# A change to a kernel

A Trainium2 kernel in raw Bass. Each change is traced through the code before it is run; then its result is given, and at the end why.

## The inputs

From the reference program:

~~~python
kernel_name = 'mk_gnn_preln_d1_gnn_r64_6fc7b8'
_drawn_inputs = setup_inputs
def setup_inputs(seed: int=0):
    np.random.seed(seed)
    _w = jnp.asarray
    def _rec_inputs():
        import jax
        import jax.numpy as jnp
        _gk = jax.random.key(seed)
        x = -0.0003713 + 1 * jax.random.normal(jax.random.fold_in(_gk, 1), (100000, 256), jnp.float32)
        src = jax.random.randint(jax.random.fold_in(_gk, 2), (25000,), 0, 100000, jnp.int32)
        dst = jax.random.randint(jax.random.fold_in(_gk, 3), (25000,), 0, 100000, jnp.int32)
        _o = jnp.argsort(dst, stable=True)
        src = src[_o]
        dst = dst[_o]
        return (x, src, dst)
    x, src, dst = _rec_inputs()
    def _L0_gnn_setup():
        import jax, jax.numpy as jnp
        import numpy as np
        N = 50000
        E = 12500
        F = 256
        H = 4
        D = 64
        HD = H * D
        key = jax.random.key(seed)
        ks = jax.random.split(key, 16)
        s = 0.05
        inp = {'feat': jax.random.normal(ks[0], (N, F), jnp.float32), 'src': jax.random.randint(ks[1], (E,), 0, N, dtype=jnp.int32), 'dst': jax.random.randint(ks[2], (E,), 0, N, dtype=jnp.int32), 'Wq': jax.random.normal(ks[3], (F, HD), jnp.float32) * s, 'bq': jnp.zeros((HD,), jnp.float32), 'Wk': jax.random.normal(ks[4], (F, HD), jnp.float32) * s, 'bk': jnp.zeros((HD,), jnp.float32), 'Wv': jax.random.normal(ks[5], (F, HD), jnp.float32) * s, 'bv': jnp.zeros((HD,), jnp.float32), 'Wskip': jax.random.normal(ks[6], (F, HD), jnp.float32) * s, 'bskip': jnp.zeros((HD,), jnp.float32), 'Wg': jax.random.normal(ks[7], (3 * HD, 1), jnp.float32) * s, 'bg': jnp.zeros((1,), jnp.float32), 'ln_scale': jnp.ones((HD,), jnp.float32), 'ln_bias': jnp.zeros((HD,), jnp.float32), 'prelu_alpha': jnp.asarray(0.25, jnp.float32)}
        return inp
    _L0_gnn_all = _L0_gnn_setup()
    _L0_gnn_in = {k: v for k, v in _L0_gnn_all.items() if k in ('Wq', 'bq', 'Wk', 'bk', 'Wv', 'bv', 'Wskip', 'bskip', 'Wg', 'bg', 'ln_scale', 'ln_bias', 'prelu_alpha')}
    del _L0_gnn_all
    return {'x': x, 'src': src, 'dst': dst, 'L0_gnn_Wq': _L0_gnn_in['Wq'], 'L0_gnn_bq': _L0_gnn_in['bq'], 'L0_gnn_Wk': _L0_gnn_in['Wk'], 'L0_gnn_bk': _L0_gnn_in['bk'], 'L0_gnn_Wv': _L0_gnn_in['Wv'], 'L0_gnn_bv': _L0_gnn_in['bv'], 'L0_gnn_Wskip': _L0_gnn_in['Wskip'], 'L0_gnn_bskip': _L0_gnn_in['bskip'], 'L0_gnn_Wg': _L0_gnn_in['Wg'], 'L0_gnn_bg': _L0_gnn_in['bg'], 'L0_gnn_ln_scale': _L0_gnn_in['ln_scale'], 'L0_gnn_ln_bias': _L0_gnn_in['ln_bias'], 'L0_gnn_prelu_alpha': _L0_gnn_in['prelu_alpha']}
def setup_inputs(seed=0):
    import zlib
    import numpy as np
    out = dict(_drawn_inputs(seed))
    spreads = {'L0_gnn_bq': (0.0, 0.8),
     'L0_gnn_bk': (0.0, 0.8),
     'L0_gnn_bv': (0.0, 0.273),
     'L0_gnn_bskip': (0.0, 0.1),
     'L0_gnn_ln_scale': (1.0, 0.2),
     'L0_gnn_ln_bias': (0.0, 0.1)}
    factors = {'L0_gnn_Wq': 8.0, 'L0_gnn_Wk': 8.0}
    for name, (base, spread) in spreads.items():
        noise = np.random.default_rng([zlib.crc32(name.encode()), seed]).standard_normal(out[name].shape)
        drawn = base * np.exp(spread * noise) if base else spread * noise
        out[name] = jnp.asarray(drawn.astype(out[name].dtype))
    for name, factor in factors.items():
        out[name] = (out[name] * factor).astype(out[name].dtype)
    return out
~~~

## The kernel

This version passes the check below. Parts that the changes do not touch are left out, as marked.

~~~python
import concourse.bass as bass
from concourse import mybir
from contextlib import ExitStack
def gnn_layer(nc, x, src, dst, w_q, b_q, w_k, b_k, w_v, b_v, w_skip, b_skip, w_gate, b_gate,
              ln_scale, ln_bias, prelu_alpha, out):
    fp32 = mybir.dt.float32
    bf16 = mybir.dt.bfloat16
    i32 = mybir.dt.int32
    ALU = mybir.AluOpType
    ACT = mybir.ActivationFunctionType
    AX = mybir.AxisListType
    P = 128
    N, F = x.shape
    C = F // P
    EPS = 1e-5
    R = 4
    ROWS = P * R
    BLOCKS = -(-N // ROWS)
    XS = 8
    US = 4
    AHEAD = 5
    FIRST_SLOT = BLOCKS % XS
    MAIN = (BLOCKS - 1 - AHEAD) // XS
    E = src.shape[0]
    H = 4
    D = F // H
    V = D + 2
    T = -(-E // P)
    G = -(-T // R)
    TP = G * R
    HALF = TP // 2
    SCORE_SCALE = float(D) ** -0.5
    BIG = 1e30
    SKIP_ROW = float(1 << 20)
    META = 2 * R + R * H
    EU = 8
    EMAIN = (G - 2) // EU
    WB = dict(q=0, k=F, v=2 * F, s=2 * F + H * (D + 1), d=2 * F + H * (D + 1) + F + 1)
    BW = WB['d'] + F + 1
    def block_rows(tensor, k, j=None):
        if isinstance(k, int) and k == BLOCKS - 1:
            return tensor[N - ROWS:N, :].rearrange("(p r) f -> p (r f)", r=R)
        blocks = tensor[0:(BLOCKS - 1) * ROWS, :].rearrange("(n p r) f -> n p (r f)", p=P, r=R)
        if isinstance(k, int):
            return blocks[k, :, :]
        return blocks[bass.ds(k, 1), :, :].rearrange("n p m -> p (n m)")
    ctx = ExitStack()
    with ctx:
        def sb(name, shape, dt=fp32):
            return ctx.enter_context(nc.sbuf_tensor(name, shape, dt))
        def ps(name, shape, dt=fp32):
            return ctx.enter_context(nc.psum_tensor(name, shape, dt))
        def sem(name):
            return ctx.enter_context(nc.semaphore(name))
# ... lines 55 to 80 left out
        eps4 = sb("eps4", [P, 2 * R])
        xt = sb("xt", [P, XS, R * F])
# ... lines 83 to 119 left out
        vals = sb("vals", [P, R, H * V])
# ... lines 121 to 125 left out
        eexp = sb("eexp", [P, 2, R])
        egt = sb("egt", [P, R])
        omg = sb("omg", [P, R])
        coef = sb("coef", [P, R * H])
        mix = wy[:, 0, :, 0:F]
        mixn = wy[:, 1, :, 0:F]
        mbias = sb("mbias", [P, R])
        mstats = sb("mstats", [P, R, 6])
        mmv = sb("mmv", [P, R, 2])
        mrstd = sb("mrstd", [P, R])
        xstats = sb("xstats", [P, 2, R, 6])
        xmv = sb("xmv", [P, 2, R, 2])
        xrstd = sb("xrstd", [P, 2, R])
        pool_mark = sb("pool_mark", [P, 2, EU])
        wait_mark = sb("wait_mark", [P, 1])
        sq_scr = sb("sq_scr", [P, R, F])
        ssq = sb("ssq", [P, 2, R])
        egate = sb("egate", [P, 2, R])
        root_eps = sb("root_eps", [P, 1])
        xbias = sb("xbias", [P, 2, R])
        gate2 = sb("gate2", [P, 2, R])
        yscale = sb("yscale", [P, 2, R])
        hT_ps = ps("hT_ps", [P, 2, 512])
        y_ps = ps("y_ps", [P, R, 512])
        agg_ps = ps("agg_ps", [P, 512])
        carry_ps = ps("carry_ps", [P, 512])
        ehT_ps = hT_ps[:, 0, :]
        qk_ps = y_ps[:, 0, :]
# ... lines 154 to 157 left out
        eqT_ps = hT_ps[0:R * H, 1, P:2 * P]
        tmax_ps = hT_ps[:, 1, 2 * P:3 * P]
        cmax_ps = hT_ps[:, 1, 3 * P:3 * P + H]
        loaded = sem("weights_loaded")
        ident_ready = sem("ident_ready")
        setup_step = sem("setup_step")
        setup_done = sem("setup_done")
        x_loaded = [sem(f"x_loaded{s}") for s in range(XS)]
        u_stored = [sem(f"u_stored{s}") for s in range(US)]
        xstats_ready = sem("xstats_ready")
        xmv_ready = sem("xmv_ready")
        xvar_ready = sem("xvar_ready")
        xrstd_ready = sem("xrstd_ready")
        xbias_ready = sem("xbias_ready")
        e_xbias_ready = sem("e_xbias_ready")
        xn_ready = sem("xn_ready")
        hTps_ready = sem("hTps_ready")
        hT_ready = sem("hT_ready")
        y_ready = sem("y_ready")
        ysq_ready = sem("ysq_ready")
        egate_ready = sem("egate_ready")
        yscaled = sem("yscaled")
        gstep = sem("gstep")
        yscale_ready = sem("yscale_ready")
        u_ready = sem("u_ready")
# ... lines 183 to 185 left out
        NLOAD = 9 + 4 * C
# ... lines 187 to 240 left out
        LOOP_TURN = [None]
        def steady(engine, step, first, last):
            for k in range(first, XS):
                step(k, k)
            with engine.Fori(1, MAIN) as i:
                LOOP_TURN[0] = i
                for j in range(XS):
                    step(i * XS + j, j)
            for k in range(MAIN * XS, last):
                step(k, k % XS)
        def live(k, shift):
            return not isinstance(k, int) or 0 <= k + shift < BLOCKS
        def turns(k, j, n, shift):
            if isinstance(k, int):
                return (k + shift) // n
            return LOOP_TURN[0] * (XS // n) + (j + shift) // n
        @block.sync
        def _(sp):
            for k in range(2):
                sp.dma_start(xt[:, k, :], block_rows(x, k)).then_inc(x_loaded[k], 16)
            sp.dma_start(gate_rows[:, :, :], w_gate.rearrange("(o a f) c -> o (a f c)", o=1, a=3).to_broadcast([P, 3 * F])).then_inc(loaded, 16)
            for c in range(C):
                for w_sb, w in ((wskip_sb[:, c, 0:F], w_skip), (wq_sb[:, c, :], w_q), (wk_sb[:, c, :], w_k)):
                    sp.dma_start(w_sb, w[c * P:(c + 1) * P, :]).then_inc(loaded, 16)
                sp.dma_start(wv_sb[:, c, :, 0:D], w_v[c * P:(c + 1) * P, :].rearrange("p (h d) -> p h d", h=H)).then_inc(loaded, 16)
            for row, vec, n in ((bskip_bc, b_skip, F), (bq_bc, b_q, F), (bk_bc, b_k, F), (bv_bc, b_v, F), (lns_bc, ln_scale, F), (lnb_bc, ln_bias, F),
                                (alpha_bc, prelu_alpha, 1), (bgate_bc, b_gate, 1)):
                sp.dma_start(row[:, 0:n], vec.rearrange("(o f) -> o f", o=1).to_broadcast([P, n])).then_inc(loaded, 16)
            def step(k, j):
                if live(k, AHEAD):
                    if not isinstance(k, int) or k + AHEAD >= XS:
                        sp.wait_ge(pos_ready, k + AHEAD - XS + 1)
                    s = (j + AHEAD) % XS
                    sp.dma_start(xt[:, s, :], block_rows(x, k + AHEAD)).then_inc(x_loaded[s], 16)
                if live(k, -3):
                    sp.wait_ge(row_ready, k - 2)
                    if isinstance(k, int) and k - 3 == BLOCKS - 1:
                        for s in range(US):
                            sp.wait_ge(u_stored[s], 16 * ((BLOCKS - 1) // US + (s < (BLOCKS - 1) % US)))
                    s = (j - 3) % US
                    sp.dma_start(block_rows(out, k - 3), ut[:, s, :]).then_inc(u_stored[s], 16)
            sp.wait_ge(table_step, 1)
            full = E // (2 * P)
            for n, (vec, shift) in enumerate(((src, 0), (dst, 0), (dst, 1))):
                left = E - full * 2 * P - shift
                sp.dma_start(nat_i[0:full, n, :], vec[shift:shift + full * 2 * P].rearrange("(p m) -> p m", p=full)).then_inc(edges_loaded, 16)
                sp.dma_start(nat_i[full:full + 1, n, 0:left],
                             vec[full * 2 * P + shift:E].rearrange("(p m) -> p m", p=1)).then_inc(edges_loaded, 16)
            for k in range(2, AHEAD):
                sp.dma_start(xt[:, k, :], block_rows(x, k)).then_inc(x_loaded[k], 16)
            steady(sp, step, 0, BLOCKS + 3)
            for s in range(US):
                sp.wait_ge(u_stored[s], 16 * (BLOCKS // US + (s < BLOCKS % US)))
            sp.sem_inc(dense_written, 1)
        def e_steady(engine, step, first, last):
            for g in range(first, EU):
                step(g, g)
            with engine.Fori(1, EMAIN) as i:
                LOOP_TURN[0] = i
                for j in range(EU):
                    step(i * EU + j, j)
            for g in range(EMAIN * EU, last):
                step(g, g % EU)
        def e_live(g, shift):
            return not isinstance(g, int) or 0 <= g + shift < G
        def e_past(g, shift):
            return not isinstance(g, int) or g + shift >= 0
        def e_turns(g, j, n, shift):
            if isinstance(g, int):
                return (g + shift) // n
            return LOOP_TURN[0] * (EU // n) + (j + shift) // n
        @block.gpsimd
        def _(pool):
            nc.gpsimd.memset(ones3[:, :], 1.0).then_inc(ident_ready, 1)
            nc.gpsimd.memset(nhalf[:, :], -0.5).then_inc(ident_ready, 1)
            nc.gpsimd.memset(root_eps[:, :], EPS ** 0.5).then_inc(ident_ready, 1)
            nc.gpsimd.memset(one4[:, :], 1.0).then_inc(ident_ready, 1)
            nc.gpsimd.memset(eps4[:, :], EPS).then_inc(ident_ready, 1)
            nc.gpsimd.memset(ident[:, :], 0.0).then_inc(ident_ready, 1)
            nc.gpsimd.memset(last_row[:, :], 0.0).then_inc(ident_ready, 1)
            nc.gpsimd.memset(nat_i[:, 0, :], 0).then_inc(ident_ready, 1)
            nc.gpsimd.memset(nat_i[:, 1, :], N).then_inc(ident_ready, 1)
            nc.gpsimd.memset(nat_i[:, 2, :], N + 1).then_inc(ident_ready, 1)
            pool.wait_ge(ident_ready, 10)
            nc.gpsimd.affine_select(out=ident[:, :], in_=ident[:, :], compare_op=ALU.not_equal, fill=1.0, base=0,
                                    pattern=[[-1, P]], channel_multiplier=1).then_inc(ident_ready, 1)
            nc.gpsimd.affine_select(out=last_row[:, :], in_=last_row[:, :], compare_op=ALU.not_equal, fill=1.0, base=-(P - 1),
                                    pattern=[[0, P]], channel_multiplier=1).then_inc(ident_ready, 1)
            pool.wait_ge(ident_ready, 12)
            nc.gpsimd.memset(key_cols[:, 0:1], -1.0).then_inc(table_step, 1)
            last_node = pool.to_reg(N - 1)
            def x_rstd(k, b):
                if not isinstance(k, int) or k >= 2:
                    pool.wait_ge(xn_ready, k - 1)
                pool.wait_ge(xmv_ready, k + 1)
                nc.gpsimd.tensor_tensor(xrstd[:, b, :], xmv[:, b, :, 1], eps4[:, 0:R], ALU.add).then_inc(xvar_ready, 1)
                pool.wait_ge(xvar_ready, k + 1)
                nc.gpsimd.tensor_tensor(xrstd[:, b, :], xrstd[:, b, :], nhalf[:, 0:R], ALU.pow).then_inc(xrstd_ready, 1)
            def y_scale(k, b):
                pool.wait_ge(egate_ready, 2 * k + 2)
                nc.gpsimd.tensor_tensor(yscale[:, b, :], gate2[:, b, :], ssq[:, b, :], ALU.add).then_inc(gstep, 1)
                pool.wait_ge(gstep, k + 1)
                nc.gpsimd.tensor_tensor(yscale[:, b, :], yscale[:, b, :], nhalf[:, 0:R], ALU.pow).then_inc(yscale_ready, 1)
            def step(k, j):
                if live(k, -1):
                    y_scale(k - 1, (j - 1) % 2)
                if live(k, 3):
                    x_rstd(k + 3, (j + 1) % 2)
                if isinstance(k, int) and k == BLOCKS - 4:
                    gather_first(0, 0)
                if isinstance(k, int) and k == BLOCKS - 3:
                    gather_tiles(0, 0, R // 2, R)
                if isinstance(k, int) and k == BLOCKS - 2:
                    gather_first(1, 1)
                if isinstance(k, int) and k == BLOCKS - 1:
                    gather_tiles(1, 1, R // 2, R)
            def gather_first(g, j):
                if e_past(g, -EU):
                    pool.wait_ge(scattered[j % US], 16 * R * (e_turns(g, j, US, -EU) + 1))
                pool.wait_ge(table_ready, 1)
                if isinstance(g, int):
                    nc.gpsimd.tensor_copy(idx_b[:, j % EU, :], rows_idx[:, g, :]).then_inc(e_idx_ready, 1)
                else:
                    nc.gpsimd.tensor_copy(idx_b[:, j % EU, :], rows_idx[:, bass.ds(g, 1), :].rearrange("p a b -> p (a b)")).then_inc(e_idx_ready, 1)
                pool.wait_ge(e_idx_ready, g + 1)
                if e_past(g, -2):
                    pool.wait_ge(e_xn_ready, R * (g - 1))
                if e_past(g, -XS):
                    pool.wait_ge(e_prelu_ready, g - XS + 1)
                else:
                    pool.wait_ge(pos_ready, BLOCKS - XS + g + 1)
                nc.gpsimd.tensor_tensor(pool_mark[:, 0, j % EU:j % EU + 1], one4[:, 0:1], one4[:, 0:1], ALU.add)
                gather_tiles(g, j, 0, R // 2)
            def gather_tiles(g, j, first, last):
                for r in range(first, last):
                    nc.gpsimd.indirect_dma_start(
                        out=xsrc[:, j % 2, r * F:(r + 1) * F], out_offset=None, in_=x[:, :],
                        in_offset=bass.IndirectOffsetOnAxis(ap=idx_b[:, j % EU, r:r + 1], axis=0),
                        bounds_check=last_node, oob_is_err=True).then_inc(src_loaded[j % 2], 16)
                    nc.gpsimd.indirect_dma_start(
                        out=xt[:, (j + FIRST_SLOT) % XS, r * F:(r + 1) * F], out_offset=None, in_=x[:, :],
                        in_offset=bass.IndirectOffsetOnAxis(ap=idx_b[:, j % EU, R + r:R + r + 1], axis=0),
                        bounds_check=last_node, oob_is_err=True).then_inc(dst_loaded[j % XS], 16)
            def edge_rstd(g, b):
                pool.wait_ge(e_mv_ready, g + 1)
                nc.gpsimd.tensor_tensor(erstd[:, b, :], emv[:, b, :, 1], eps4[:, :], ALU.add).then_inc(e_rstep, 1)
                pool.wait_ge(e_rstep, g + 1)
                nc.gpsimd.tensor_tensor(erstd[:, b, :], erstd[:, b, :], nhalf[:, :], ALU.pow).then_inc(e_rstd_ready, 1)
            x_rstd(0, 0)
            x_rstd(1, 1)
            x_rstd(2, 0)
            steady(pool, step, 0, BLOCKS + 2)
            def e_step(g, j):
# ... lines 394 to 399 left out
                if e_live(g, -3):
                    pool.wait_ge(e_mmv_ready, g - 2)
                    nc.gpsimd.tensor_tensor(mrstd[:, :], mmv[:, :, 1], eps4[:, 0:R], ALU.add).then_inc(e_mrstep, 1)
                    pool.wait_ge(e_mrstep, g - 2)
                    nc.gpsimd.tensor_tensor(mrstd[:, :], mrstd[:, :], nhalf[:, 0:R], ALU.pow).then_inc(e_mrstd_ready, 1)
                if e_live(g, -4):
                    s = (j - 4) % US
                    if isinstance(g, int) and g == 4:
                        pool.wait_ge(dense_written, 1)
                    pool.wait_ge(e_row_ready, g - 3)
                    nc.gpsimd.tensor_tensor(pool_mark[:, 1, j % EU:j % EU + 1], one4[:, 0:1], one4[:, 0:1], ALU.add)
                    for r in range(R):
# ... lines 412 to 417 left out
            for s in range(US):
                pool.wait_ge(scattered[s], 16 * R * (G // US + (s < G % US)))
        @block.vector
        def _(dve):
            setup_count = [0]
            def chain(ins):
                setup_count[0] += 1
                ins.then_inc(setup_step, 1)
                dve.wait_ge(setup_step, setup_count[0])
            def x_stats(k, j):
                b = j % 2
                dve.wait_ge(x_loaded[j % XS], 16 * (turns(k, j, XS, 0) + 1))
                for r in range(R):
                    last = nc.vector.bn_stats(xstats[:, b, r, :], xt[:, j % XS, r * F:(r + 1) * F])
                last.then_inc(xstats_ready, 1)
                dve.wait_ge(xstats_ready, k + 1)
                nc.vector.memset(wait_mark[:, :], 0.0)
                for r in range(R):
                    last = nc.vector.bn_aggr(xmv[:, b, r, :], xstats[:, b, r, :])
                last.then_inc(xmv_ready, 1)
            def x_bias(k, j):
                b = j % 2
                dve.wait_ge(xrstd_ready, k + 1)
                if not isinstance(k, int) or k >= 2:
                    dve.wait_ge(xn_ready, k - 1)
                nc.vector.scalar_tensor_tensor(out=xbias[:, b, :], in0=xmv[:, b, :, 0], scalar=-1.0, in1=xrstd[:, b, :],
                                               op0=ALU.mult, op1=ALU.mult).then_inc(xbias_ready, 1)
            def edge_stats(g, j):
                b = j % 2
                dve.wait_ge(src_loaded[j % 2], 16 * R * (e_turns(g, j, 2, 0) + 1))
                dve.wait_ge(dst_loaded[j % XS], 16 * R * (e_turns(g, j, XS, 0) + 1))
                for r in range(R):
                    nc.vector.bn_stats(estats[:, b, r, :], xsrc[:, j % 2, r * F:(r + 1) * F])
# ... lines 451 to 458 left out
            def edge_bias(g, j):
                b = j % 2
                dve.wait_ge(e_rstd_ready, g + 1)
                nc.vector.scalar_tensor_tensor(out=ebias[:, b, :], in0=emv[:, b, :, 0], scalar=-1.0, in1=erstd[:, b, :],
                                               op0=ALU.mult, op1=ALU.mult).then_inc(e_xbias_ready, 1)
            def step(k, j):
                if live(k, 3):
                    x_stats(k + 3, j + 3)
                if live(k, 0):
                    for half in range(2):
                        dve.wait_ge(ysq_ready, 4 * k + 2 * half + 2)
                        sl = slice(2 * half, 2 * half + 2)
                        nc.vector.tensor_tensor(wy[:, j % 2, sl, :], y_ps[:, sl, 0:F + 1],
                                                lns_bc[:, None, :].to_broadcast([P, 2, F + 1]), ALU.mult).then_inc(yscaled, 1)
                if live(k, 3):
                    x_bias(k + 3, j + 3)
                if live(k, -3):
                    s = (j - 3) % US
                    dve.wait_ge(neg_ready, k - 2)
                    dve.wait_ge(pos_ready, k - 2)
                    nc.vector.scalar_tensor_tensor(out=ut[:, s, :], in0=neg[:, (j - 3) % 2, :], scalar=negalpha_bc[:, 0:1],
                                                   in1=pos[:, (j - 3) % 2, :], op0=ALU.mult, op1=ALU.add).then_inc(row_ready, 1)
                if live(k, -1):
                    s = (j - 1) % US
                    dve.wait_ge(yscale_ready, k)
                    dve.wait_ge(yscaled, 2 * k)
                    if not isinstance(k, int) or k - 1 >= US:
                        dve.wait_ge(u_stored[s], 16 * turns(k, j, US, -1))
                    for r in range(R):
                        last = nc.vector.scalar_tensor_tensor(out=ut[:, s, r * F:(r + 1) * F], in0=wy[:, (j - 1) % 2, r, 0:F],
                                                              scalar=yscale[:, (j - 1) % 2, r:r + 1], in1=lnb_bc[:, :],
                                                              op0=ALU.mult, op1=ALU.add)
                    last.then_inc(u_ready, 1)
                    dve.wait_ge(u_ready, k)
                    nc.vector.scalar_tensor_tensor(out=pos[:, (j - 1) % 2, :], in0=ut[:, s, :], scalar=0.0,
                                                   in1=xt[:, (j - 1) % XS, :], op0=ALU.max, op1=ALU.add).then_inc(pos_ready, 1)
                if isinstance(k, int) and k == BLOCKS:
                    edge_stats(0, 0)
                if isinstance(k, int) and k == BLOCKS + 1:
                    edge_bias(0, 0)
            def split_bias(lo, hi):
# ... lines 500 to 502 left out
                chain(nc.vector.tensor_tensor(left, row, part[:, 0, :], ALU.subtract))
                chain(nc.vector.tensor_copy(part[:, 1, :], left))
                chain(nc.vector.tensor_tensor(left, left, part[:, 1, :], ALU.subtract))
                chain(nc.vector.tensor_copy(part[:, 2, :], left))
                chain(nc.vector.tensor_scalar(sel, part[:, 0, :], ident[0:3, 0:1], None, ALU.mult))
                chain(nc.vector.scalar_tensor_tensor(out=sel, in0=part[:, 1, :], scalar=ident[0:3, 1:2],
                                                     in1=sel, op0=ALU.mult, op1=ALU.add))
                nc.vector.scalar_tensor_tensor(out=bias3[:, lo:hi], in0=part[:, 2, :], scalar=ident[0:3, 2:3],
                                               in1=sel, op0=ALU.mult, op1=ALU.add).then_inc(setup_done, 1)
            x_stats(0, 0)
            x_stats(1, 1)
            dve.wait_ge(loaded, 16 * NLOAD)
            dve.wait_ge(ident_ready, 12)
            chain(nc.vector.memset(lns_bc[:, F:F + 1], 1.0))
            chain(nc.vector.tensor_tensor(g13_bc[:, :], gate_rows[:, 0, :], gate_rows[:, 2, :], ALU.add))
            chain(nc.vector.tensor_tensor(g23_bc[:, :], gate_rows[:, 1, :], gate_rows[:, 2, :], ALU.subtract))
            for c in range(C):
                chain(nc.vector.reduce_sum(wmean[:, c:c + 1], wskip_sb[:, c, 0:F], AX.X))
                chain(nc.vector.tensor_scalar(wmean[:, c:c + 1], wmean[:, c:c + 1], 1.0 / F, None, ALU.mult))
                chain(nc.vector.tensor_scalar(wd_sb[:, c, 0:F], wskip_sb[:, c, 0:F], wmean[:, c:c + 1], None, ALU.subtract))
                chain(nc.vector.tensor_tensor_reduce(out=setup_scr[:, :], in0=wskip_sb[:, c, 0:F], in1=g13_bc[:, :], scale=1.0,
                                                     scalar=0.0, op0=ALU.mult, op1=ALU.add, accum_out=wd_sb[:, c, F:F + 1]))
            chain(nc.vector.reduce_sum(wmean[:, C:C + 1], bskip_bc[:, :], AX.X))
            chain(nc.vector.tensor_scalar(wmean[:, C:C + 1], wmean[:, C:C + 1], 1.0 / F, None, ALU.mult))
            bd = WB['d']
# ... lines 528 to 542 left out
            SRC, DST, DSTROW, OUTROW, EQNEXT = range(5)
# ... lines 544 to 566 left out
            def column(n, h):
                return (agg_ps, carry_ps)[h][:, n * HALF:(n + 1) * HALF]
# ... lines 569 to 584 left out
            chain(nc.vector.tensor_tensor(meta[:, :, R:2 * R], key_g, last_key, ALU.not_equal))
            nc.vector.tensor_scalar(meta[:, :, R:2 * R], meta[:, :, R:2 * R], -BIG, None, ALU.mult).then_inc(table_ready, 1)
            dve.wait_ge(table_ready, 1)
            steady(dve, step, 0, BLOCKS + 3)
            def edge_meta(g, j):
                rows = meta[:, g, :] if isinstance(g, int) else meta[:, bass.ds(g, 1), :].rearrange("p a b -> p (a b)")
                nc.vector.tensor_copy(meta_b[:, j % 2, :], rows).then_inc(e_meta_ready, 1)
            def edge_score(g, j):
                dve.wait_ge(e_qk_copied, R * g + R)
                if e_past(g, -1):
                    dve.wait_ge(e_scoreT_ready, g)
                q, k = qk_ring[:, j % 2, :, 0:F], qk_ring[:, j % 2, :, F:2 * F]
                nc.vector.tensor_tensor(q, q, k, ALU.mult).then_inc(e_prod_ready, 1)
                dve.wait_ge(e_prod_ready, g + 1)
                nc.vector.tensor_reduce(score[:, j % 2, :].rearrange("p (r h) -> p r h", h=H), q.rearrange("p r (h d) -> p r h d", h=H),
                                        AX.X, ALU.add).then_inc(e_score_ready, 1)
            def edge_scan(g, j):
                dve.wait_ge(e_scoreT_ready, g + 1)
                nc.vector.tensor_scalar(seg_mask[:, 1:P + 1], eqT_ps, 1.0, BIG, ALU.subtract, ALU.mult).then_inc(e_scan, 1)
                dve.wait_ge(e_scan, 2 * g + 1)
                nc.vector.tensor_tensor_scan(run_max[:, :], seg_mask[:, 0:P], scoreT_ps, -BIG, ALU.add, ALU.max).then_inc(e_scan, 1)
                dve.wait_ge(e_scan, 2 * g + 2)
                nc.vector.tensor_tensor_scan(seg_maxT[0:R * H, ::-1], seg_mask[:, P:0:-1], run_max[:, ::-1], -BIG,
                                             ALU.add, ALU.max).then_inc(e_tmax_ready, 1)
            def edge_tile_max(g, j):
                dve.wait_ge(e_tmax_ps_ready, g + 1)
                nc.vector.tensor_copy(tile_max[:, :], tmax_ps[:, 0:R * H]).then_inc(e_tmax_ready, 1)
            def edge_same(g, j):
                dve.wait_ge(e_keyrow_ready, g + 1)
                nc.vector.tensor_tensor(same[:, j % 2, :].rearrange("p (r e) -> p r e", r=R),
                                        keyrow_ps.rearrange("p (r e) -> p r e", r=R),
                                        meta_b[:, j % 2, 0:R].unsqueeze(2).to_broadcast([P, R, P]), ALU.is_equal).then_inc(e_same_ready, 1)
            def edge_max(g, j, r):
                dve.wait_ge(e_cmax_ps_ready, R * g + r + 1)
                if r == 0:
                    dve.wait_ge(e_tmax_ready, 2 * g + 2)
                nc.vector.tensor_tensor(carry_max[:, r, :], cmax_ps, meta_b[:, j % 2, R + r:R + r + 1].to_broadcast([P, H]), ALU.add).then_inc(e_cmax_ready, 1)
                dve.wait_ge(e_cmax_ready, R * g + r + 1)
                nc.vector.tensor_tensor(maxes[:, j % 2, r, :], tile_max[:, r * H:(r + 1) * H], carry_max[:, r, :],
                                        ALU.max).then_inc(e_max_ready, 1)
            def edge_exponents(g, j):
                if e_past(g, -1):
                    dve.wait_ge(e_aw_ready, g)
                dve.wait_ge(e_max_ready, R * g + R)
                m = maxes[:, j % 2, :, :].rearrange("p r h -> p (r h)")
                nc.vector.tensor_tensor(expo[:, 0, :], score[:, j % 2, :], m, ALU.subtract)
                nc.vector.tensor_tensor(expo[:, 1, :], carry_max[:, :, :].rearrange("p r h -> p (r h)"), m,
                                        ALU.subtract).then_inc(e_expo_ready, 1)
            def edge_values(g, j):
                dve.wait_ge(e_aw_ready, g + 1)
                dve.wait_ge(e_vsk_copied, 2 * (R * g + R))
                if e_past(g, -1):
                    dve.wait_ge(e_agg_ps_ready, R * g)
                nc.vector.tensor_tensor(vals[:, :, :].rearrange("p r (h v) -> p (r h) v", h=H), v_ring[:, j % 4, :, :],
                                        aw[:, j % 2, 0, :].unsqueeze(2).to_broadcast([P, R * H, V]), ALU.mult).then_inc(e_vals_ready, 1)
            def edge_aggregate(g, j, r):
                dve.wait_ge(e_agg_ps_ready, R * g + r + 1)
                dve.wait_ge(e_carried, R * g + r + 1)
                nc.vector.tensor_tensor(state[:, j % 2, r, :], agg_ps[:, 0:H * V], carried[:, :], ALU.add).then_inc(e_state_ready, 1)
# ... lines 644 to 677 left out
            def edge_mix_stats(g, j):
                dve.wait_ge(e_mix, 4 * g + 3)
                for r in range(R):
                    last = nc.vector.bn_stats(mstats[:, r, :], mix[:, r, :])
                last.then_inc(e_mix, 1)
                dve.wait_ge(e_mix, 4 * g + 4)
                nc.vector.memset(wait_mark[:, :], 0.0)
                for r in range(R):
                    last = nc.vector.bn_aggr(mmv[:, r, :], mstats[:, r, :])
                last.then_inc(e_mmv_ready, 1)
            def edge_mix_bias(g, j):
                dve.wait_ge(e_mrstd_ready, g + 1)
                nc.vector.scalar_tensor_tensor(out=mbias[:, :], in0=mmv[:, :, 0], scalar=-1.0, in1=mrstd[:, :],
                                               op0=ALU.mult, op1=ALU.mult).then_inc(e_mbias_ready, 1)
            def edge_ln_scale(g, j):
                dve.wait_ge(e_mixn_ready, g + 1)
                nc.vector.tensor_tensor(mixn, mixn, lns_bc[:, None, 0:F].to_broadcast([P, R, F]), ALU.mult).then_inc(e_u0, 1)
            def edge_ln_bias(g, j):
                s = j % US
                dve.wait_ge(e_u0, g + 1)
                if isinstance(g, int) and g == 0:
                    dve.wait_ge(dense_written, 1)
                if e_past(g, -US):
                    dve.wait_ge(scattered[s], 16 * R * e_turns(g, j, US, 0))
                nc.vector.tensor_tensor(ut[:, s, :].rearrange("p (r f) -> p r f", r=R), mixn,
                                        lnb_bc[:, None, :].to_broadcast([P, R, F]), ALU.add).then_inc(e_u_ready, 1)
            def edge_positive(g, j):
                s = j % US
                dve.wait_ge(e_u_ready, g + 1)
                nc.vector.scalar_tensor_tensor(out=pos[:, j % 2, :], in0=ut[:, s, :], scalar=0.0,
                                               in1=xt[:, (j + FIRST_SLOT) % XS, :], op0=ALU.max, op1=ALU.add).then_inc(e_prelu_ready, 1)
            def edge_row(g, j):
                dve.wait_ge(e_relu_ready, g + 1)
                dve.wait_ge(e_prelu_ready, g + 1)
                nc.vector.scalar_tensor_tensor(out=ut[:, j % US, :], in0=neg[:, j % 2, :], scalar=negalpha_bc[:, 0:1],
                                               in1=pos[:, j % 2, :], op0=ALU.mult, op1=ALU.add).then_inc(e_row_ready, 1)
            def e_step(g, j):
                if e_live(g, -1):
# ... lines 716 to 754 left out
                if e_live(g, -4):
                    edge_row(g - 4, j - 4)
                if e_live(g, -2):
                    edge_aggregate(g - 2, j - 2, 3)
                if e_live(g, -1):
                    edge_max(g - 1, j - 1, 3)
                    edge_exponents(g - 1, j - 1)
                if e_live(g, -3):
                    edge_mix_bias(g - 3, j - 3)
            e_steady(dve, e_step, 0, G + 4)
        @block.scalar
        def _(act):
            act.wait_ge(ident_ready, 12)
            def x_norm(k, j):
                b = j % 2
                act.wait_ge(xbias_ready, k + 1)
                if not isinstance(k, int) or k >= 2:
                    act.wait_ge(hTps_ready, 2 * (k - 1))
                for r in range(R):
                    last = nc.scalar.activation(xn[:, b, r * F:(r + 1) * F], xt[:, j % XS, r * F:(r + 1) * F], ACT.Identity,
                                                bias=xbias[:, b, r:r + 1], scale=xrstd[:, b, r:r + 1])
                last.then_inc(xn_ready, 1)
            def relu_transposed(k, b):
                if not isinstance(k, int) or k >= 2:
                    act.wait_ge(y_ready, 2 * (k - 1))
                for half in range(2):
                    act.wait_ge(hTps_ready, 2 * k + half + 1)
                    nc.scalar.activation(hT[:, b, half * 512:(half + 1) * 512], hT_ps[:, half, :], ACT.Relu).then_inc(hT_ready, 1)
            def step(k, j):
                if live(k, -1):
                    b = (j - 1) % 2
                    act.wait_ge(yscaled, 2 * k)
                    nc.scalar.activation(egate[:, b, :], wy[:, b, :, F], ACT.Exp, scale=-1.0).then_inc(egate_ready, 1)
                    act.wait_ge(egate_ready, 2 * k - 1)
                    nc.scalar.activation(gate2[:, b, :], egate[:, b, :], ACT.Square, scale=EPS ** 0.5,
                                         bias=root_eps[:, 0:1]).then_inc(egate_ready, 1)
                if live(k, 1):
                    relu_transposed(k + 1, (j + 1) % 2)
                if live(k, 2):
                    x_norm(k + 2, j + 2)
                if live(k, 0):
                    for r in range(R):
                        if r == 0 and (not isinstance(k, int) or k >= 2):
                            act.wait_ge(gstep, k - 1)
                        if r % 2 == 0:
                            act.wait_ge(y_ready, 2 * k + r // 2 + 1)
                        nc.scalar.activation(sq_scr[:, r, :], y_ps[:, r, 0:F], ACT.Square, scale=F ** -0.5,
                                             accum_out=ssq[:, j % 2, r:r + 1]).then_inc(ysq_ready, 1)
                if live(k, -2):
                    act.wait_ge(u_ready, k - 1)
                    if not isinstance(k, int) or k >= 4:
                        act.wait_ge(row_ready, k - 3)
                    nc.scalar.activation(neg[:, j % 2, :], ut[:, (j - 2) % US, :], ACT.Relu, scale=-1.0).then_inc(neg_ready, 1)
            x_norm(0, 0)
            x_norm(1, 1)
            relu_transposed(0, 0)
            steady(act, step, 0, BLOCKS + 2)
            def edge_norm(g, j, r):
                b = j % 2
                act.wait_ge(e_xbias_ready, g + 1)
                if e_past(g, -1):
                    act.wait_ge(e_hTps_ready, R * (g - 1) + r + 1)
                for side, rows in enumerate((xsrc[:, j % 2, :], xt[:, (j + FIRST_SLOT) % XS, :])):
                    c = side * R + r
                    last = nc.scalar.activation(xn[:, side, r * F:(r + 1) * F], rows[:, r * F:(r + 1) * F], ACT.Identity,
                                                bias=ebias[:, b, c:c + 1], scale=erstd[:, b, c:c + 1])
                last.then_inc(e_xn_ready, 1)
            def edge_relu(t, b):
                act.wait_ge(e_hTps_ready, t + 1)
                nc.scalar.activation(hT[:, b, 0:512], ehT_ps, ACT.Relu).then_inc(e_hT_ready, 1)
            def rescale_carried(g, j, r):
                act.wait_ge(e_agg_ps_ready, R * g + r + 1)
                act.wait_ge(e_aw_ready, g + 1)
                for h in range(H):
                    last = nc.scalar.activation(carried[:, h * V:(h + 1) * V], carry_ps[:, h * V:(h + 1) * V], ACT.Copy,
                                                scale=aw[:, j % 2, 1, r * H + h:r * H + h + 1])
                last.then_inc(e_carried, 1)
            def e_step(g, j):
                for r in range(R):
# ... lines 834 to 851 left out
                        nc.scalar.copy(sk_ring[:, j % 4, r, :], sk_ps).then_inc(e_vsk_copied, 1)
                    if r in (1, 2) and e_live(g, -2):
                        rescale_carried(g - 2, j - 2, r - 1)
                    if r == 0 and e_live(g, -2):
                        act.wait_ge(e_expo_ready, g - 1)
                        nc.scalar.activation(aw[:, j % 2, :, :], expo[:, :, :], ACT.Exp, scale=SCORE_SCALE).then_inc(e_aw_ready, 1)
                    if r == 0 and e_live(g, -3):
                        act.wait_ge(e_logit_ready, g - 2)
                        nc.scalar.activation(eexp[:, (j - 3) % 2, :], logit[:, :], ACT.Exp, scale=-1.0).then_inc(e_eexp_ready, 1)
                    if r == 2 and e_live(g, 1):
                        edge_norm(g + 1, j + 1, 0)
                        edge_norm(g + 1, j + 1, 1)
                        edge_norm(g + 1, j + 1, 2)
                    if r == 2 and e_live(g, -4):
                        act.wait_ge(e_u_ready, g - 3)
                        if e_past(g, -6):
                            act.wait_ge(e_row_ready, g - 5)
                        u = ut[:, (j - 4) % US, :]
                        nc.scalar.activation(neg[:, j % 2, :], u, ACT.Relu, scale=-1.0).then_inc(e_relu_ready, 1)
                    if r == 3 and e_live(g, 1):
                        edge_norm(g + 1, j + 1, 3)
                    if r == 1 and e_live(g, -4):
                        act.wait_ge(e_mbias_ready, g - 3)
                        if e_past(g, -5):
                            act.wait_ge(e_u_ready, g - 4)
                        for q in range(R):
                            last = nc.scalar.activation(mixn[:, q, :], mix[:, q, :], ACT.Identity,
                                                        bias=mbias[:, q:q + 1], scale=mrstd[:, q:q + 1])
                        last.then_inc(e_mixn_ready, 1)
                    if r == 3 and e_live(g, -2):
                        rescale_carried(g - 2, j - 2, 3)
            for r in range(R):
                edge_norm(0, 0, r)
            edge_relu(0, 0)
            e_steady(act, e_step, 0, G + 4)
        @block.tensor
        def _(pe):
            pe.wait_ge(ident_ready, 12)
            def transposes(k, b):
                pe.wait_ge(xn_ready, k + 1)
                for half in range(2):
                    if not isinstance(k, int) or k >= 1:
                        pe.wait_ge(hT_ready, 2 * (k - 1) + half + 1)
                    for q in range(4):
                        c = 4 * half + q
                        last = nc.tensor.transpose(hT_ps[:, half, q * P:(q + 1) * P], xn[:, b, c * P:(c + 1) * P], ident[:, :])
                    last.then_inc(hTps_ready, 1)
            def project(k, b):
                for r in range(R):
                    if r % 2 == 0:
                        pe.wait_ge(hT_ready, 2 * k + r // 2 + 1)
                        if not isinstance(k, int) or k >= 1:
                            pe.wait_ge(yscaled, 2 * (k - 1) + r // 2 + 1)
                    nc.tensor.matmul(y_ps[:, r, 0:F + 1], ones3[:, :], bias3[:, WB["d"]:WB["d"] + F + 1], start=True, stop=False)
                    for c in range(C):
# ... lines 907 to 910 left out
            def step(k, j):
                if live(k, 1):
                    transposes(k + 1, (j + 1) % 2)
                if live(k, 0):
                    project(k, j % 2)
            transposes(0, 0)
            pe.wait_ge(table_step, 2)
            for h in range(2):
                for n in range(5):
                    last = nc.tensor.transpose((agg_ps, carry_ps)[h][:, n * HALF:(n + 1) * HALF], nat_f[:, n, h * P:(h + 1) * P],
                                               ident[0:HALF, 0:HALF])
            last.then_inc(table_ps_ready, 1)
            pe.wait_ge(setup_done, 1)
            step(0, 0)
            pe.wait_ge(table_step, 3)
            nc.tensor.matmul(agg_ps[:, 0:TP], last_row[:, :], key_cols[:, 0:TP], start=True, stop=True).then_inc(table_ps_ready, 1)
            steady(pe, step, 1, BLOCKS)
            pe.wait_ge(setup_done, 2)
            pe.wait_ge(yscaled, 2 * BLOCKS)
            def edge_transposes(g, r):
                t = g * R + r
                pe.wait_ge(e_xn_ready, t + 1)
                if e_past(g, -1) or r >= 1:
                    pe.wait_ge(e_hT_ready, t)
                for side in range(2):
                    for c in range(C):
# ... lines 937 to 939 left out
            def project_edges(out_ps, side, r, weights, at, n):
                nc.tensor.matmul(out_ps, ones3[:, :], bias3[:, at:at + n], start=True, stop=False)
                for c in range(C):
                    last = nc.tensor.matmul(out_ps, hT[:, r % 2, (side * C + c) * P:(side * C + c + 1) * P], weights[c],
                                            start=False, stop=(c == C - 1))
                return last
            def score_rows(g, j):
                pe.wait_ge(e_score_ready, g + 1)
                pe.wait_ge(e_meta_ready, g + 1)
                if e_past(g, -1):
                    pe.wait_ge(e_max_ready, R * g)
                nc.tensor.transpose(scoreT_ps, score[:, j % 2, :], ident[:, :])
                nc.tensor.transpose(eqT_ps, meta_b[:, j % 2, 2 * R:META], ident[:, :]).then_inc(e_scoreT_ready, 1)
            def tile_maxima(g, j):
                pe.wait_ge(e_tmax_ready, 2 * g + 1)
                carried_max(g, j, 0)
                nc.tensor.transpose(tmax_ps, seg_maxT[:, :], ident[:, :]).then_inc(e_tmax_ps_ready, 1)
                if e_past(g, -1):
                    pe.wait_ge(e_same_ready, g)
                for r in range(R):
                    last = nc.tensor.transpose(keyrow_ps[:, r * P:(r + 1) * P], meta_b[:, j % 2, r:r + 1].to_broadcast([P, P]), ident[:, :])
                last.then_inc(e_keyrow_ready, 1)
            def carried_max(g, j, r):
                if e_past(g, -1) or r >= 1:
                    pe.wait_ge(e_max_ready, R * g + r)
                prev = maxes[:, (j - (r == 0)) % 2, (r - 1) % R, :]
                nc.tensor.matmul(cmax_ps, last_row[:, :], prev, start=True, stop=True).then_inc(e_cmax_ps_ready, 1)
            def aggregate(g, j, r):
                pe.wait_ge(e_vals_ready, g + 1)
                pe.wait_ge(e_same_ready, g + 1)
                if e_past(g, -1) or r >= 1:
                    pe.wait_ge(e_state_ready, R * g + r)
                nc.tensor.matmul(agg_ps[:, 0:H * V], same[:, j % 2, r * P:(r + 1) * P], vals[:, r, :], start=True, stop=True)
                prev = state[:, (j - (r == 0)) % 2, (r - 1) % R, :]
                nc.tensor.matmul(carry_ps[:, 0:H * V], last_row[:, :], prev, start=True, stop=True).then_inc(e_agg_ps_ready, 1)
            def e_step(g, j):
                for r in range(R):
                    t = g * R + r
                    if e_live(g, 0):
                        pe.wait_ge(e_hT_ready, t + 1)
                        if e_past(g, -1) or r >= 1:
                            pe.wait_ge(e_qk_copied, t)
                        project_edges(qk_ps[:, 0:F], 0, r, [wq_sb[:, c, :] for c in range(C)], WB['q'], F)
                        project_edges(qk_ps[:, F:2 * F], 1, r, [wk_sb[:, c, :] for c in range(C)], WB['k'], F).then_inc(e_qk_ps_ready, 1)
# ... lines 984 to 1009 left out
_NAMES = ['x', 'src', 'dst', 'L0_gnn_Wq', 'L0_gnn_bq', 'L0_gnn_Wk', 'L0_gnn_bk', 'L0_gnn_Wv', 'L0_gnn_bv',
          'L0_gnn_Wskip', 'L0_gnn_bskip', 'L0_gnn_Wg', 'L0_gnn_bg', 'L0_gnn_ln_scale', 'L0_gnn_ln_bias',
          'L0_gnn_prelu_alpha']
def kernel(**inputs):
# ... lines 1014 to 1018 left out
    for name in _NAMES:
# ... lines 1020 to 1023 left out
        args.append(nc.dram_tensor(f"in_{name}", a.shape, mybir.dt.from_np(a.dtype), kind="ExternalInput").ap())
    shape = inputs['x'].shape
    args.append(nc.dram_tensor("out_rows", shape, mybir.dt.float32, kind="ExternalOutput").ap())
# ... lines 1027 to 1030 left out
~~~

## The check

Each version is built for the chip and then run in the instruction-level simulator with its race detector on. The run must end, and the outputs must be finite and agree with the reference within bounds. A version can fail by a data race, a semaphore race, a deadlock, NaN or inf, wrong values, a read of memory that it has not written, or a refusal by the build. The simulator fills memory that was never written with NaN and refuses most reads of bytes that still belong to an earlier tile.

## Change 1, to the kernel above

~~~diff
--- before.py
+++ after.py
@@ -135,6 +135,7 @@
         mrstd = sb("mrstd", [P, R])
         xstats = sb("xstats", [P, 2, R, 6])
         xmv = sb("xmv", [P, 2, R, 2])
+        var_scale = sb("var_scale", [P, R])
         xrstd = sb("xrstd", [P, 2, R])
         pool_mark = sb("pool_mark", [P, 2, EU])
         wait_mark = sb("wait_mark", [P, 1])
@@ -167,6 +168,7 @@
         xstats_ready = sem("xstats_ready")
         xmv_ready = sem("xmv_ready")
         xvar_ready = sem("xvar_ready")
+        xrow_ready = sem("xrow_ready")
         xrstd_ready = sem("xrstd_ready")
         xbias_ready = sem("xbias_ready")
         e_xbias_ready = sem("e_xbias_ready")
@@ -313,6 +315,8 @@
         def _(pool):
             nc.gpsimd.memset(ones3[:, :], 1.0).then_inc(ident_ready, 1)
             nc.gpsimd.memset(nhalf[:, :], -0.5).then_inc(ident_ready, 1)
+            nc.gpsimd.memset(var_scale[:, 0:R - 1], 1.0).then_inc(ident_ready, 1)
+            nc.gpsimd.memset(var_scale[:, R - 1:R], 1.0 / F).then_inc(ident_ready, 1)
             nc.gpsimd.memset(root_eps[:, :], EPS ** 0.5).then_inc(ident_ready, 1)
             nc.gpsimd.memset(one4[:, :], 1.0).then_inc(ident_ready, 1)
             nc.gpsimd.memset(eps4[:, :], EPS).then_inc(ident_ready, 1)
@@ -321,20 +325,23 @@
             nc.gpsimd.memset(nat_i[:, 0, :], 0).then_inc(ident_ready, 1)
             nc.gpsimd.memset(nat_i[:, 1, :], N).then_inc(ident_ready, 1)
             nc.gpsimd.memset(nat_i[:, 2, :], N + 1).then_inc(ident_ready, 1)
-            pool.wait_ge(ident_ready, 10)
+            pool.wait_ge(ident_ready, 12)
             nc.gpsimd.affine_select(out=ident[:, :], in_=ident[:, :], compare_op=ALU.not_equal, fill=1.0, base=0,
                                     pattern=[[-1, P]], channel_multiplier=1).then_inc(ident_ready, 1)
             nc.gpsimd.affine_select(out=last_row[:, :], in_=last_row[:, :], compare_op=ALU.not_equal, fill=1.0, base=-(P - 1),
                                     pattern=[[0, P]], channel_multiplier=1).then_inc(ident_ready, 1)
-            pool.wait_ge(ident_ready, 12)
+            pool.wait_ge(ident_ready, 14)
             nc.gpsimd.memset(key_cols[:, 0:1], -1.0).then_inc(table_step, 1)
             last_node = pool.to_reg(N - 1)
             def x_rstd(k, b):
                 if not isinstance(k, int) or k >= 2:
                     pool.wait_ge(xn_ready, k - 1)
                 pool.wait_ge(xmv_ready, k + 1)
-                nc.gpsimd.tensor_tensor(xrstd[:, b, :], xmv[:, b, :, 1], eps4[:, 0:R], ALU.add).then_inc(xvar_ready, 1)
-                pool.wait_ge(xvar_ready, k + 1)
+                pool.wait_ge(xrow_ready, 2 * k + 2)
+                nc.gpsimd.tensor_tensor(xrstd[:, b, :], xmv[:, b, :, 1], var_scale[:, :], ALU.mult).then_inc(xvar_ready, 1)
+                pool.wait_ge(xvar_ready, 2 * k + 1)
+                nc.gpsimd.tensor_tensor(xrstd[:, b, :], xrstd[:, b, :], eps4[:, 0:R], ALU.add).then_inc(xvar_ready, 1)
+                pool.wait_ge(xvar_ready, 2 * k + 2)
                 nc.gpsimd.tensor_tensor(xrstd[:, b, :], xrstd[:, b, :], nhalf[:, 0:R], ALU.pow).then_inc(xrstd_ready, 1)
             def y_scale(k, b):
                 pool.wait_ge(egate_ready, 2 * k + 2)
@@ -427,12 +434,12 @@
             def x_stats(k, j):
                 b = j % 2
                 dve.wait_ge(x_loaded[j % XS], 16 * (turns(k, j, XS, 0) + 1))
-                for r in range(R):
+                for r in range(R - 1):
                     last = nc.vector.bn_stats(xstats[:, b, r, :], xt[:, j % XS, r * F:(r + 1) * F])
                 last.then_inc(xstats_ready, 1)
                 dve.wait_ge(xstats_ready, k + 1)
                 nc.vector.memset(wait_mark[:, :], 0.0)
-                for r in range(R):
+                for r in range(R - 1):
                     last = nc.vector.bn_aggr(xmv[:, b, r, :], xstats[:, b, r, :])
                 last.then_inc(xmv_ready, 1)
             def x_bias(k, j):
@@ -512,7 +519,7 @@
             x_stats(0, 0)
             x_stats(1, 1)
             dve.wait_ge(loaded, 16 * NLOAD)
-            dve.wait_ge(ident_ready, 12)
+            dve.wait_ge(ident_ready, 14)
             chain(nc.vector.memset(lns_bc[:, F:F + 1], 1.0))
             chain(nc.vector.tensor_tensor(g13_bc[:, :], gate_rows[:, 0, :], gate_rows[:, 2, :], ALU.add))
             chain(nc.vector.tensor_tensor(g23_bc[:, :], gate_rows[:, 1, :], gate_rows[:, 2, :], ALU.subtract))
@@ -764,7 +771,7 @@
             e_steady(dve, e_step, 0, G + 4)
         @block.scalar
         def _(act):
-            act.wait_ge(ident_ready, 12)
+            act.wait_ge(ident_ready, 14)
             def x_norm(k, j):
                 b = j % 2
                 act.wait_ge(xbias_ready, k + 1)
@@ -774,6 +781,14 @@
                     last = nc.scalar.activation(xn[:, b, r * F:(r + 1) * F], xt[:, j % XS, r * F:(r + 1) * F], ACT.Identity,
                                                 bias=xbias[:, b, r:r + 1], scale=xrstd[:, b, r:r + 1])
                 last.then_inc(xn_ready, 1)
+            def row_stats(k, j):
+                b, row = j % 2, xt[:, j % XS, (R - 1) * F:R * F]
+                act.wait_ge(x_loaded[j % XS], 16 * (turns(k, j, XS, 0) + 1))
+                nc.scalar.activation(vals[:, 2 * b, 0:F], row, ACT.Identity, scale=1.0 / F,
+                                     accum_out=xmv[:, b, R - 1, 0:1]).then_inc(xrow_ready, 1)
+                act.wait_ge(xrow_ready, 2 * k + 1)
+                nc.scalar.activation(vals[:, 2 * b + 1, 0:F], row, ACT.Square, scale=-1.0, bias=xmv[:, b, R - 1, 0:1],
+                                     accum_out=xmv[:, b, R - 1, 1:2]).then_inc(xrow_ready, 1)
             def relu_transposed(k, b):
                 if not isinstance(k, int) or k >= 2:
                     act.wait_ge(y_ready, 2 * (k - 1))
@@ -781,6 +796,8 @@
                     act.wait_ge(hTps_ready, 2 * k + half + 1)
                     nc.scalar.activation(hT[:, b, half * 512:(half + 1) * 512], hT_ps[:, half, :], ACT.Relu).then_inc(hT_ready, 1)
             def step(k, j):
+                if live(k, 3):
+                    row_stats(k + 3, j + 3)
                 if live(k, -1):
                     b = (j - 1) % 2
                     act.wait_ge(yscaled, 2 * k)
@@ -805,7 +822,10 @@
                     if not isinstance(k, int) or k >= 4:
                         act.wait_ge(row_ready, k - 3)
                     nc.scalar.activation(neg[:, j % 2, :], ut[:, (j - 2) % US, :], ACT.Relu, scale=-1.0).then_inc(neg_ready, 1)
+            row_stats(0, 0)
+            row_stats(1, 1)
             x_norm(0, 0)
+            row_stats(2, 2)
             x_norm(1, 1)
             relu_transposed(0, 0)
             steady(act, step, 0, BLOCKS + 2)
@@ -861,7 +881,6 @@
                     if r == 2 and e_live(g, 1):
                         edge_norm(g + 1, j + 1, 0)
                         edge_norm(g + 1, j + 1, 1)
-                        edge_norm(g + 1, j + 1, 2)
                     if r == 2 and e_live(g, -4):
                         act.wait_ge(e_u_ready, g - 3)
                         if e_past(g, -6):
@@ -869,6 +888,7 @@
                         u = ut[:, (j - 4) % US, :]
                         nc.scalar.activation(neg[:, j % 2, :], u, ACT.Relu, scale=-1.0).then_inc(e_relu_ready, 1)
                     if r == 3 and e_live(g, 1):
+                        edge_norm(g + 1, j + 1, 2)
                         edge_norm(g + 1, j + 1, 3)
                     if r == 1 and e_live(g, -4):
                         act.wait_ge(e_mbias_ready, g - 3)
@@ -886,7 +906,7 @@
             e_steady(act, e_step, 0, G + 4)
         @block.tensor
         def _(pe):
-            pe.wait_ge(ident_ready, 12)
+            pe.wait_ge(ident_ready, 14)
             def transposes(k, b):
                 pe.wait_ge(xn_ready, k + 1)
                 for half in range(2):
~~~

### Trace

1. The hunks, in order.
 - New SBUF tensor `var_scale` `[P, R]`.
 - New semaphore `xrow_ready`.
 - Two new Pool memsets fill `var_scale`, each adding one to `ident_ready`.
 - Pool waits on `ident_ready` move 10→12 and 12→14. `x_rstd` gains a wait on `xrow_ready` and a multiply by `var_scale`, so `xvar_ready` gets two increments per block.
 - `x_stats` on DVE covers rows 0 to 2 only.
 - DVE, ACT and PE waits on `ident_ready` become 14.
 - New ACT `row_stats` reads `xt` and writes `vals` slices and `xmv[:, b, 3, 0:2]`.
 - `row_stats` is called at the head of ACT `step` for k + 3, and three times in the prologue.
 - `edge_norm(g + 1, j + 1, 2)` moves from r == 2 to r == 3.

2. `ident_ready` count. The memsets are ones3, nhalf, two for var_scale, root_eps, one4, eps4, ident, last_row and three for nat_i. That is 12, matching `pool.wait_ge(ident_ready, 12)`. Two affine_selects make 14, matching all four later waits. Pool itself waits for 14 before `x_rstd`, so `var_scale` is complete before it is read.

3. Arithmetic. With F = 256, Identity with `scale=1.0 / F` sums to the mean. Square with scale -1 and bias mean gives (mean - x)^2, and its accumulator holds 256 times the variance. `var_scale` is 1 for rows 0..2, where bn_aggr already gives the variance, and 1/256 for row 3. EPS is then added and the power -0.5 taken. `x_bias` reads the means of all four rows in column 0. The values match what bn_aggr would give, up to fp32 rounding.

4. Is the accumulator read stale as the bias of the next ACT instruction? The Trainium skill's VectorE page says a ScalarE accumulator output used by the next op without a semaphore is stale. Here `act.wait_ge(xrow_ready, 2 * k + 1)` stands between them. For k = 0 it waits 1; for k = 1 it waits 3 after two earlier increments; for k = 100 it waits 201. Only ACT increments this semaphore, and each value needs exactly the increments issued so far. Pool waits 2, 4, ..., 392 for k = 195, so both columns of row 3 have landed.

5. Who still reads `xmv[:, b, 3, :]` when `row_stats(k + 3)` overwrites it? The same b belongs to block k + 1. The readers are Pool's multiply, DVE's `x_bias(k + 1)` and ACT's own Square in `row_stats(k + 1)`, which takes column 0 as its bias. ACT in step k - 1 ran `x_norm(k + 1)`, which waits `xbias_ready` at k + 2. That increment follows `x_bias(k + 1)`, which waited on `xrstd_ready`, which followed Pool's read.
 - In the prologue, `row_stats(2, 2)` reuses b = 0 after `x_norm(0, 0)` waited 1.
 - `row_stats(3)` in step 0 reuses b = 1 after `x_norm(1, 1)` waited 2.
 - The `x_norm(0, 0)` placed between `row_stats(1, 1)` and `row_stats(2, 2)` is what orders that first reuse.

6. Could DVE and ACT touch the same `xmv` bytes? DVE writes r = 0..2 and ACT writes r = 3, so the bytes are disjoint. DVE reads row 3 in `x_bias` only after `xrstd_ready`, which follows Pool's `xrow_ready` wait. No direct DVE wait is needed, because the chain passes through Pool's two `xvar_ready` stages.

7. `xvar_ready`: block k uses 2k + 1 after the multiply and 2k + 2 after the add. For k = 0 these are 1 and 2; for k = 3 they are 7 and 8. Every in-place pass over `xrstd` waits for the previous one. The first write into `xrstd[:, b]` still follows `xn_ready` at k - 1, so `x_norm(k - 2)` has finished reading it. No other printed line waits on `xvar_ready`.

8. `xt` slots. `row_stats(k, j)` waits `16 * (turns(k, j, XS, 0) + 1)`. In the loop with i = 1, j = 5, the call gives block 16, j = 8: turns = 1 + 1 = 2, so the wait is 48, the third load of slot 0 (blocks 0, 8, 16). Can the reload of a slot overtake ACT's read? SP reloads for block m after `pos_ready` m - 7, that is after pos of block m - 8. That needs its `y` result, hence its `xn`, hence `xbias`, `xrstd` and `xrow_ready` of the block. Both new reads are covered, and the next DMA's increments cannot meet the earlier wait.
 - BLOCKS = 196 and MAIN = 23, so the loop ends at k = 183 and touches block 186. Afterwards `live(k, 3)` stops at k = 192, block 195.
 - The edge gather into `xt` waits on `pos_ready` of the slot's last dense user, so it is ordered the same way.

9. `vals` as scratch. Its width is H * V = 4 * 66 = 264, so 0:256 fits. Indices 2b and 2b + 1 are 0..3, within R = 4. Rewrites of slice 2b two blocks later follow the `xbias_ready` wait of step 5. The first edge writer is DVE's `edge_values`, issued after DVE `x_bias(195)` waited on `xrstd_ready` 196, which Pool raised after `xrow_ready` 392. It rewrites all 264 columns. PE's `aggregate` reads after `e_vals_ready`. Whether a view of `vals` is made in lines 83 to 125, or used in setup, is left out; no printed setup line names it.

10. Prologue progress. Does `row_stats(2, 2)` block something its load needs? Block 2 is loaded by SP after `sp.wait_ge(table_step, 1)`, raised by Pool's `key_cols` memset before any `x_rstd`. The edge-index DMAs before the load have no printed wait. Pool's `x_rstd(0)` needs `xrow_ready` 2 and `x_rstd(1)` needs 4, both raised before ACT waits on `xbias_ready` 1. `x_rstd(2)` needs `xn_ready` 1 and `xrow_ready` 6; `x_norm(0)` precedes `row_stats(2)` on ACT. No cycle appears. Some DVE prologue lines are left out; the diff does not alter them.

11. Steady progress. Pool step k needs `xrow_ready` 2k + 8, raised at the head of ACT step k. ACT there needs only block k + 3, loaded in SP step k - 2, after `pos_ready` k - 4. That value comes from DVE step k - 4, and SP's preceding step k - 3 needs `row_ready` k - 5, from DVE step k - 3, which needs `neg` of ACT step k - 4. All of these are behind ACT step k, so the new wait cannot close a loop.

12. The moved `edge_norm`. `e_xn_ready` still rises in tile order 0, 1, 2, 3. Does anything need tile (g + 1, 2) before ACT reaches r == 3 of g? PE's `edge_transposes(g + 1, 2)` waits `e_hT_ready` at t, which needs the relu of tile (g + 1, 1). That relu in turn needs ehT_ps transposed one tile at a time. ACT's `e_step` relu calls are left out. Pool's gather waits on `e_xn_ready` in multiples of R, which already depended on tile 3, and tile 3 was already behind the `e_u_ready` wait. The slot rule `e_hTps_ready >= R * g + 3` is unchanged and easily met by PE in step g.

13. Legality. Row 3's operands are fp32 SBUF with `[P, 1]` bias and accumulators. Pool's multiply uses SBUF only. Identity, Square, float scale and `accum_out` all appear in equivalent printed calls. The growth is 16 bytes per partition before padding.

14. Weighing: the riskiest new access is ACT's overwrite of `xmv[:, b, R - 1, :]` for block k + 3, closed by `act.wait_ge(xbias_ready, k + 1)` in the earlier `x_norm`. The remaining uncertainty is the unseen use of `vals` during setup. No fault follows from the printed lines, so the forecast is that the version will pass.

Verdict before the run: it passes the check (chance of passing: 86 in 100).

### Result

The version passed the check.

## Why change 1 passed

A near version was refused by the build:

~~~text
AssertionError: ran out of SBUF while allocating tensor sq_scr (dt.float32[128, 4, 256]); need 4096B, have 2912B (base=226432, top=229344)
  line 1048, in kernel: gnn_layer(nc, *args)
  line 143, in gnn_layer: sq_scr = sb("sq_scr", [P, R, F])
  line 50, in sb: return ctx.enter_context(nc.sbuf_tensor(name, shape, dt))
~~~

From that version to this one:

~~~diff
--- before.py
+++ after.py
@@ -140,5 +140,4 @@
         pool_mark = sb("pool_mark", [P, 2, EU])
         wait_mark = sb("wait_mark", [P, 1])
-        row_scr = sb("row_scr", [P, 2, 2, F])
         sq_scr = sb("sq_scr", [P, R, F])
         ssq = sb("ssq", [P, 2, R])
@@ -786,8 +785,8 @@
                 b, row = j % 2, xt[:, j % XS, (R - 1) * F:R * F]
                 act.wait_ge(x_loaded[j % XS], 16 * (turns(k, j, XS, 0) + 1))
-                nc.scalar.activation(row_scr[:, b, 0, :], row, ACT.Identity, scale=1.0 / F,
+                nc.scalar.activation(vals[:, 2 * b, 0:F], row, ACT.Identity, scale=1.0 / F,
                                      accum_out=xmv[:, b, R - 1, 0:1]).then_inc(xrow_ready, 1)
                 act.wait_ge(xrow_ready, 2 * k + 1)
-                nc.scalar.activation(row_scr[:, b, 1, :], row, ACT.Square, scale=-1.0, bias=xmv[:, b, R - 1, 0:1],
+                nc.scalar.activation(vals[:, 2 * b + 1, 0:F], row, ACT.Square, scale=-1.0, bias=xmv[:, b, R - 1, 0:1],
                                      accum_out=xmv[:, b, R - 1, 1:2]).then_inc(xrow_ready, 1)
             def relu_transposed(k, b):
~~~

The tightest place is SBUF space. The near version declared `row_scr` as `[P, 2, 2, F]`: 2 × 2 × 256 × 4 = 4096 bytes per partition. The builder then stopped at `sq_scr`, needing 4096 bytes with 2912 left (229344 − 226432), 1184 short. This version writes the same throwaway results to `vals[:, 2 * b, 0:F]` and `vals[:, 2 * b + 1, 0:F]`, which were already allocated, so 4096 bytes come back and only `var_scale` is new. The deciding rule, that every tensor must fit below the builder's top, comes from the message. The Trainium skill's SBUF page gives about 208 KiB usable after descriptor scratch, while the message's top is 229344, 32 bytes under 224 KiB. The first is an amount, the second an end address.

The reuse is sound because, in the printed lines, `vals` is first needed in `edge_values`. DVE issues that after `dve.wait_ge(xrstd_ready, k + 1)` for the last block, which Pool raised after `pool.wait_ge(xrow_ready, 2 * k + 2)`. Both ACT scratch writes have then finished. `row_stats(k + 3)` overwrites the row-3 statistics of block k + 1 only after `x_norm(k + 1)` passed `act.wait_ge(xbias_ready, k + 1)`, taken for that block. The near run shows only the space refusal; a missing wait was not run.

The trace in hindsight. The forecast was right. Steps 5 and 9 decide it: the reuse of `xmv` is closed by the `xbias_ready` wait, and the scratch in `vals` by Pool's wait on `xrow_ready` 392. Step 13 counted 16 bytes of growth but never asked why `vals` served as scratch; a 4096-byte buffer would not have fitted. Step 9 left open an unseen use of `vals` during setup, step 10 the left-out DVE prologue lines, and step 12 the left-out relu calls. The pass settles those doubts for the simulator's check; it settles nothing about the chip.

To carry over. When a change borrows an existing buffer as scratch to save SBUF, check that its last scratch write is ordered before the first real writer by a chain of waits, and add up the bytes that a separate buffer would have cost.
